# A change to a kernel

A Trainium2 kernel in Tile for eight cores. Each change is traced through the code before it is run; then its result is given, and at the end why.

## The inputs

From the reference program:

~~~python
kernel_name = 'mk_flamingo_gated_d1_seqx_r4_4d35fd'
~~~

The reference program's inputs, by name, type and shape, before any split over the cores:

~~~text
x: bfloat16 [16, 128, 512]
ctx_2048: bfloat16 [16, 128, 512]
g_xattn: bfloat16 [1]
g_ffn: bfloat16 [1]
L0_ffn_w_router: bfloat16 [512, 16]
L0_ffn_w_gate: bfloat16 [16, 512, 256]
L0_ffn_w_up: bfloat16 [16, 512, 256]
L0_ffn_w_down: bfloat16 [16, 256, 512]
L0_ffn_w_sh_gate: bfloat16 [512, 1408]
L0_ffn_w_sh_up: bfloat16 [512, 1408]
L0_ffn_w_sh_down: bfloat16 [1408, 512]
L0_ffn_w_sh_expert_gate: bfloat16 [512, 1]
~~~

## The kernel

This version passes the check below.

~~~python
import concourse.bass as bass
import concourse.tile as tile
from concourse import mybir
from concourse.libnrt import PhysicalAddress, get_dma_mask_from_physical, logical_to_physical_core_id
from concourse.masks import make_identity
BF = mybir.dt.bfloat16
F32 = mybir.dt.float32
I32 = mybir.dt.int32
ALU = mybir.AluOpType
ACT = mybir.ActivationFunctionType
GROUP = [list(range(8))]
NB, P, M = 2, 128, 512
E, F, SF = 16, 256, 1408
KT = 4
NSF = SF // 128
EPS = 1e-5
HM = 256
C = 96
NT = E * C // 128
ORDER = [4 * q + k for q in range(E // 4) for k in (3, 0, 1, 2)]
SAFE = 72.0
T = NB * P
MAGIC = 0x5F3759DF - (2 << 23)
def input_shard_spec():
    ax = ("core_a", "core_b", "hbm")
    return {"x": (ax, None, None), "ctx_2048": (ax, None, None)}
def kernel(tc, ins, outs):
    nc = tc.nc
    out = outs[0]
    mult, add, sub = ALU.mult, ALU.add, ALU.subtract
    with (
        tc.sbuf_pool(name="wts", bufs=1) as wp,
        tc.sbuf_pool(name="cst", bufs=1) as cp,
        tc.sbuf_pool(name="work", bufs=2) as kp,
        tc.psum_pool(name="ps", bufs=1) as pp,
        tc.manual_schedule(engines={mybir.EngineType.PE}),
    ):
        cnt = [0]
        def flat(ap):
            return ap.rearrange("p o m -> p (o m)")
        def bank(i, shape, dt=F32):
            cnt[0] += 1
            return pp.tile(shape, dt, name=f"bk{cnt[0]}", offset=2048 * i)
        xa = cp.tile([P, NB, M], BF, name="xa")
        x_sb = [xa[:, b] for b in range(NB)]
        c_sb = [cp.tile([P, M], BF, name=f"c{b}") for b in range(NB)]
        gates = cp.tile([P, 2], BF, name="gates")
        wr = cp.tile([P, KT, 17], BF, name="wr")
        for b in range(NB):
            nc.sync.dma_start(out=x_sb[b], in_=ins["x"][b])
            nc.scalar.dma_start(out=c_sb[b][:], in_=ins["ctx_2048"][b])
        nc.sync.dma_start(out=gates[:, 0:1], in_=ins["g_xattn"].rearrange("(o k) -> o k", o=1).broadcast_to([P, 1]))
        nc.sync.dma_start(out=gates[:, 1:2], in_=ins["g_ffn"].rearrange("(o k) -> o k", o=1).broadcast_to([P, 1]))
        nc.sync.dma_start(out=wr[:, :, 0:16], in_=ins["L0_ffn_w_router"].rearrange("(k p) e -> p k e", p=P))
        nc.sync.dma_start(out=wr[:, :, 16:17], in_=ins["L0_ffn_w_sh_expert_gate"].rearrange("(k p) e -> p k e", p=P),
                          allow_slow_non_contiguous=True)
        wsgu = wp.tile([P, 2, KT, SF], BF, name="wsgu", tag="wsgu")
        wsd = wp.tile([P, NSF, M], BF, name="wsd", tag="wsd")
        nc.sync.dma_start(out=wsgu[:, 0], in_=ins["L0_ffn_w_sh_gate"].rearrange("(k p) f -> p k f", p=P))
        nc.sync.dma_start(out=wsgu[:, 1], in_=ins["L0_ffn_w_sh_up"].rearrange("(k p) f -> p k f", p=P))
        nc.sync.dma_start(out=wsd[:], in_=ins["L0_ffn_w_sh_down"].rearrange("(k p) f -> p k f", p=P))
        wg = wp.tile([P, E, KT, F], BF, name="wg")
        wu = wp.tile([P, E, KT, F], BF, name="wu")
        wd = wp.tile([P, E, 2, M], BF, name="wd")
        for e in ORDER:
            nc.sync.dma_start(out=wg[:, e], in_=ins["L0_ffn_w_gate"][e].rearrange("(k p) f -> p k f", p=P))
            nc.sync.dma_start(out=wu[:, e], in_=ins["L0_ffn_w_up"][e].rearrange("(k p) f -> p k f", p=P))
            nc.sync.dma_start(out=wd[:, e], in_=ins["L0_ffn_w_down"][e].rearrange("(k p) f -> p k f", p=P))
        warm = cp.tile([P, 1], F32, name="warm")
        nc.vector.memset(warm[:], 0.0)
        nc.scalar.activation(warm[:], warm[:], ACT.Tanh)
        pidx = cp.tile([P, 1], I32, name="pidx")
        nc.gpsimd.iota(pidx[:], [[0, 1]], base=0, channel_multiplier=1)
        pbit = cp.tile([P, 1], I32, name="pbit")
        nc.vector.tensor_scalar(pbit[:], pidx[:], 16, None, op0=ALU.bitwise_and)
        masks = cp.tile([P, 2], F32, name="masks")
        mask = [masks[:, p:p + 1] for p in range(2)]
        nc.vector.tensor_scalar(mask[1], pbit[:], 1.0 / 16, None, op0=mult)
        lead = [nc.vector.tensor_scalar(mask[0], pbit[:], -1.0 / 16, 1.0, op0=mult, op1=add)]
        nhalf = cp.tile([P, 1], F32, name="nhalf")
        nc.gpsimd.memset(nhalf[:], -0.5)
        onea = cp.tile([P, 2, 32], BF, name="onea")
        ones = [onea[:, p] for p in range(2)]
        vta = cp.tile([P, 2, NB, KT, 4, 32], BF, name="vta")
        vt = [[vta[:, p, b] for p in range(2)] for b in range(NB)]
        ident = cp.tile([P, P], BF, name="ident")
        make_identity(nc, ident[:])
        for p in range(2):
            nc.gpsimd.memset(ones[p], 0.0)
            nc.gpsimd.memset(ones[p][:, 16 * p:16 * p + 16], 1.0)
        for p in range(2):
            nc.gpsimd.memset(vt[0][p], 0.0)
        tg = cp.tile([P, 2], F32, name="tg")
        tgh = cp.tile([P, 1], F32, name="tgh")
        pows = []
        def rsqrt(var, tag):
            ve = kp.tile([P, 1], F32, name="ve" + tag)
            nc.vector.tensor_scalar(ve[:], var, EPS, None, op0=add)
            rs = kp.tile([P, 1], F32, name="rs" + tag)
            pows.append(nc.gpsimd.tensor_tensor(rs[:], ve[:], nhalf[:], op=ALU.pow))
            return rs
        qa = cp.tile([P, NB, M], BF, name="qa")
        q = [qa[:, b] for b in range(NB)]
        kma = cp.tile([P, 2, NB, M], BF, name="kma")
        km = [[kma[:, p, b] for p in range(2)] for b in range(NB)]
        kone = [None]
        def behind(inst, other):
            tc.add_manual_dep(inst.ins, other.ins.name,
                              mybir.DependencyInfo(mybir.DependencyClass.NoSync, mybir.DependencyReason.DATA),
                              reason="order of the queue")
        def prep(b):
            st = kp.tile([P, 6], F32, name="sta")
            first = nc.vector.bn_stats(st[:], x_sb[b])
            behind(first, lead[0])
            mv = kp.tile([P, 2], F32, name="mva")
            nc.vector.bn_aggr(mv[:], st[:])
            rs = rsqrt(mv[:, 1:2], "a")
            k0 = nc.vector.tensor_scalar(km[b][0], c_sb[b][:], mask[0], None, op0=mult)
            lead[0] = nc.vector.tensor_scalar(q[b], x_sb[b], mv[:, 0:1], rs[:], op0=sub, op1=mult)
            behind(k0, first if b == 0 else lead[0])
            k1 = nc.vector.tensor_scalar(km[b][1], c_sb[b][:], mask[1], None, op0=mult)
            behind(k1, lead[0])
            kone[0] = k1
        def vprep(b):
            tp = bank(7, [P, KT, 4, 32], BF)
            for n in range(KT):
                nc.tensor.transpose(tp[:, n].rearrange("p a b -> p (a b)"), c_sb[b][:, n * P:(n + 1) * P], ident[:])
            for p in range(2):
                lead[0] = nc.vector.tensor_copy(vt[b][p][:, :, :, 16 * p:16 * p + 16], tp[:, :, :, 16 * p:16 * p + 16])
                behind(lead[0], kone[0])
        x1a = cp.tile([P, NB, M], F32, name="x1a")
        x1 = [x1a[:, b] for b in range(NB)]
        xna = cp.tile([P, NB, M], BF, name="xna")
        xn = [xna[:, b] for b in range(NB)]
        xnT = cp.tile([P, KT, T], BF, name="xnT")
        sta = cp.tile([P, NB, 2, 6], F32, name="sta2")
        ok = cp.tile([1, 1], I32, name="ok")
        okf = cp.tile([1, 1], F32, name="okf")
        hblk = cp.tile([P, 8], BF, name="hblk")
        bq = cp.tile([P, NB, 2], F32, name="bq")
        def bounds(b):
            for j, t in enumerate((q[b], c_sb[b][:])):
                behind(nc.vector.tensor_reduce(bq[:, b, j:j + 1], t, axis=mybir.AxisListType.X, op=ALU.max,
                                               apply_absolute_value=True), kone[0])
        def decide(bk):
            pr = kp.tile([P, NB], BF, name="bpr")
            nc.vector.scalar_tensor_tensor(pr[:], bq[:, :, 0], 0.25, bq[:, :, 1], op0=mult, op1=mult)
            ps = bank(bk, [1, NB, 8])
            for b in range(NB):
                nc.tensor.matmul(ps[:, b], lhsT=pr[:, b:b + 1], rhs=hblk[:], start=True, stop=True)
            mx = kp.tile([1, 1], F32, name="bmx")
            nc.vector.tensor_reduce(mx[:], ps[:].rearrange("p a b -> p (a b)"), axis=mybir.AxisListType.X, op=ALU.max)
            nc.vector.tensor_scalar(okf[:], mx[:], SAFE, None, op0=ALU.is_le)
            nc.vector.tensor_copy(ok[:], okf[:])
        pairs = [(b, h, p, n) for b in range(NB) for h in range(2) for p in range(2) for n in range(2)]
        sbank = [0]
        exps = []
        def emit_s(pr):
            b, h, p, npair = pr
            res = []
            for gp in range(2):
                ps = bank(2 * (sbank[0] % 3), [P, 2, M])
                sbank[0] += 1
                for n2 in range(2):
                    n = 2 * npair + n2
                    for j in range(2):
                        g = 2 * gp + j
                        nc.tensor.matmul(ps[:, j, n2 * HM:(n2 + 1) * HM],
                                         lhsT=km[b][p][32 * g:32 * g + 32, n * P:(n + 1) * P],
                                         rhs=q[b][32 * g:32 * g + 32, h * HM:(h + 1) * HM], start=True, stop=True)
                pt = kp.tile([P, 2, M], BF, name="pt", tag="pt", bufs=4)[:]
                exps.append(nc.scalar.activation(pt, ps[:], ACT.Exp, scale=0.25))
                res.append(pt)
            return res
        ab = {}
        def emit_pv(pr, pts):
            b, h, p, npair = pr
            if p == 0 and npair == 0:
                ab[0] = bank(6, [P, 2, HM])
            for k in (1, 0):
                for n2 in range(2):
                    n = 2 * npair + n2
                    for g in range(4):
                        w = vt[b][p][:, n, g, :] if k == 0 else ones[p]
                        nc.tensor.matmul(ab[0][32 * g:32 * g + 32, k, :], lhsT=w,
                                         rhs=pts[g // 2][:, g % 2, n2 * HM:(n2 + 1) * HM],
                                         start=(k == 1 and p == 0 and n == 0), stop=(p == 1 and n == KT - 1),
                                         tile_position=(0, 32 * g), skip_group_check=True)
        def post_half(b, h):
            cols = slice(h * HM, (h + 1) * HM)
            post_core([ab[0][:, k] for k in range(2)], x_sb[b][:, cols], x1[b][:, cols], sta[:, b, h], b == NB - 1 and h == 1)
        def post_core(acc, xc, x1c, stc, last):
            if last:
                o, sm = acc
            else:
                sb = kp.tile([P, 2, HM], F32, name="sb", bufs=1)
                nc.vector.tensor_copy(sb[:], ab[0][:])
                o, sm = sb[:, 0], sb[:, 1]
            tt = kp.tile([P, HM], F32, name="tt", tag="tt", bufs=1)
            nc.vector.transpose(tt[:], sm)
            rc = kp.tile([P, 8, 2], F32, name="rc")
            nc.vector.reciprocal(rc[:], tt[:].rearrange("p (b s r) -> p b s r", b=8, s=2)[:, :, :, 0])
            r2 = kp.tile([P, 8, 2, 16], F32, name="r2", tag="r2", bufs=1)
            nc.vector.tensor_scalar(r2[:], rc[:].unsqueeze(3).broadcast_to([P, 8, 2, 16]), tg[:, 0:1], None, op0=mult)
            rr = kp.tile([P, HM], F32, name="rr", tag="tt", bufs=1)
            nc.vector.transpose(rr[:], r2[:].rearrange("p b s r -> p (b s r)"))
            on = kp.tile([P, HM], F32, name="on", tag="r2", bufs=1)
            nc.vector.tensor_tensor(on[:], o, rr[:], op=mult)
            nc.vector.tensor_tensor(x1c, on[:], xc, op=add)
            nc.vector.bn_stats(stc, x1c)
        done = {}
        def post_norm(b):
            done[b] = norm_core(sta[:, b], x1[b], xn[b])
        def norm_core(st, x1b, xnb):
            mv = kp.tile([P, 2], F32, name="mvf")
            aggr = nc.vector.bn_aggr(mv[:], st)
            rs = rsqrt(mv[:, 1:2], "f")
            return aggr, nc.vector.tensor_scalar(xnb, x1b, mv[:, 0:1], rs[:], op0=sub, op1=mult)
        def post_tr(b, bk):
            tr_core([xn[b][:, k * P:(k + 1) * P] for k in range(KT)], xnT[:, :, b * P:(b + 1) * P], bk)
        def tr_core(xk, xt, bk):
            tp = bank(bk, [P, KT, P], BF)
            for k in range(KT):
                nc.tensor.transpose(tp[:, k], xk[k], ident[:])
            nc.vector.tensor_copy(xt, tp[:])
        comba = cp.tile([P, NB, E], BF, name="comba")
        comb = [comba[:, b] for b in range(NB)]
        msk = [cp.tile([P, E], BF, name=f"msk{b}") for b in range(NB)]
        pma = cp.tile([P, NB, E], BF, name="pma")
        pms = [pma[:, b] for b in range(NB)]
        good = cp.tile([1, 1], I32, name="good")
        G = [cp.tile([P, NT, P], BF, name=f"G{b}") for b in range(NB)]
        Gw = [cp.tile([P, NT, P], BF, name=f"Gw{b}") for b in range(NB)]
        GT = cp.tile([P, NB, NT, P], BF, name="GT")
        def parts(t):
            t4 = t[:].rearrange("p (q k) c -> p q k c", q=4)
            return t4[:, :, :, 0:C], t4[:, :, :, C:P]
        def spread(v):
            v4 = v.rearrange("p (q k) -> p q k", q=4)
            return (v4[:, :, 0:3].unsqueeze(3).broadcast_to([P, 4, 3, C]),
                    v4[:, :, 3:4].unsqueeze(3).broadcast_to([P, 4, 3, 32]))
        def slots(b, e):
            q, k = divmod(e, 4)
            return G[b][:, 3 * q + k, 0:C] if k < 3 else G[b][:, 3 * q:3 * q + 3, C:P]
        gatea = cp.tile([P, NB], F32, name="gatea")
        gate = [gatea[:, b:b + 1] for b in range(NB)]
        def router(b, bk):
            return route_core([xnT[:, k, b * P:(b + 1) * P] for k in range(KT)], msk[b][:], comb[b], gate[b], bk)
        def route_core(xt, mskb, combb, gateb, bk):
            lg = bank(bk, [P, 17])
            for k in range(KT):
                nc.tensor.matmul(lg[:], lhsT=xt[k], rhs=wr[:, k, :], start=k == 0, stop=k == KT - 1)
            ls = kp.tile([P, 17], F32, name="ls")
            nc.vector.tensor_copy(ls[:], lg[:])
            m8 = kp.tile([P, 8], F32, name="m8")
            nc.vector.max(m8[:], ls[:, 0:16])
            nc.vector.tensor_scalar(mskb, ls[:, 0:16], m8[:, 3:4], None, op0=ALU.is_ge)
            nm = kp.tile([P, 1], F32, name="nm")
            nc.vector.tensor_scalar(nm[:], m8[:, 0:1], -1.0, None, op0=mult)
            ex = kp.tile([P, 16], F32, name="ex")
            nc.scalar.activation(ex[:], ls[:, 0:16], ACT.Exp, bias=nm[:])
            th = kp.tile([P, 1], F32, name="th")
            nc.scalar.activation(th[:], ls[:, 16:17], ACT.Tanh, scale=0.5)
            def weights():
                em = kp.tile([P, 16], F32, name="em")
                es = kp.tile([P, 1], F32, name="es")
                nc.vector.scalar_tensor_tensor(em[:], ls[:, 0:16], m8[:, 3:4], ex[:], op0=ALU.is_ge, op1=mult, accum_out=es[:])
                er = kp.tile([P, 1], F32, name="er")
                nc.vector.reciprocal(er[:], es[:])
                nc.vector.tensor_scalar(combb, em[:], er[:], tgh[:], op0=mult, op1=mult)
                g1 = kp.tile([P, 1], F32, name="g1")
                nc.vector.tensor_scalar(g1[:], th[:], 1.0, 0.5, op0=add, op1=mult)
                nc.vector.tensor_scalar(gateb, g1[:], tgh[:], None, op0=mult)
            return weights
        def positions(b, bk):
            ps2 = bank(bk, [P, 2 * E])
            ps = ps2[:, 0:E]
            nc.tensor.matmul(ps, lhsT=ustr[:], rhs=msk[b][:], start=True, stop=b == 0)
            if b == 1:
                nc.tensor.matmul(ps, lhsT=uall[:], rhs=msk[0][:], start=False, stop=True)
                for b2 in range(NB):
                    nc.tensor.matmul(ps2[0:1, E:2 * E], lhsT=uall[:, 0:1], rhs=msk[b2][:], start=b2 == 0, stop=b2 == 1)
            pm = pms[b]
            nc.vector.scalar_tensor_tensor(pm, msk[b][:], -128.0, ps, op0=mult, op1=add)
            if b == 1:
                cm = kp.tile([1, 1], F32, name="cm")
                nc.vector.tensor_reduce(cm[:], ps2[0:1, E:2 * E], axis=mybir.AxisListType.X, op=ALU.max)
                nc.vector.tensor_scalar(good[:], cm[:], float(C), okf[:], op0=ALU.is_le, op1=mult)
            at = (iot[:].unsqueeze(1).unsqueeze(1).broadcast_to([P, 4, 3, C]),
                  iot[:].rearrange("p (k c) -> p k c", k=3).unsqueeze(1).broadcast_to([P, 4, 3, 32]))
            def onehot(q, n):
                r = slice(q, q + n)
                return [nc.vector.tensor_tensor(o[:, r], v[:, r], i[:, r], op=ALU.is_equal)
                        for o, v, i in zip(parts(G[b]), spread(pm), at)]
            return onehot
        def weigh(b, q, n):
            r = slice(q, q + n)
            return [nc.gpsimd.tensor_tensor(o[:, r], g[:, r], v[:, r], op=mult)
                    for o, g, v in zip(parts(Gw[b]), parts(G[b]), spread(comb[b]))]
        def gtrans(b, hf, bk):
            n = NT // 2
            tp = bank(bk, [P, n, P], BF)
            for t in range(n):
                nc.tensor.transpose(tp[:, t], Gw[b][:, n * hf + t, :], ident[:])
            nc.any.tensor_copy(GT[:, b, n * hf:n * hf + n, :], tp[:])
        def gather(n):
            e = ORDER[n]
            ps = bank(4 + n % 2, [P, KT, C])
            for k in range(KT):
                for b in range(NB):
                    o = ps[:, k] if e % 4 < 3 else ps[:, k].rearrange("p (a c) -> p a c", a=3)
                    nc.tensor.matmul(o, lhsT=xn[b][:, k * P:(k + 1) * P], rhs=slots(b, e), start=b == 0, stop=b == 1)
            xg = kp.tile([P, KT, C], BF, name="xg", bufs=3)
            nc.vector.tensor_copy(xg[:], ps[:])
            return xg
        def glu(act, gps, ups, shape, tag, idle=False):
            th = kp.tile(shape, BF, name="th" + tag, tag="th" + tag)
            tanh = nc.scalar.activation(th[:], gps, ACT.Tanh, scale=0.5)
            sg = kp.tile(shape, BF, name="sg" + tag, tag="sg" + tag)
            if idle == "pool":
                behind(tanh, exps[-1])
                nc.scalar.activation(th[:], th[:], ACT.Copy, bias=1.0)
                nc.gpsimd.tensor_tensor(sg[:], th[:], gps, op=mult)
                nc.gpsimd.tensor_tensor(act, sg[:], ups, op=mult)
                return
            stt = nc.vector.scalar_tensor_tensor(sg[:], th[:], 1.0, gps, op0=add, op1=mult)
            if idle:
                behind(stt, done[1][0])
                us = kp.tile(shape, BF, name="us" + tag, tag="us" + tag)
                nc.scalar.copy(us[:], ups)
                nc.gpsimd.tensor_tensor(act, sg[:], us[:], op=mult)
            else:
                nc.vector.tensor_tensor(act, sg[:], ups, op=mult)
        sacts = {}
        def sh_gu(i0, nf, b, bk, idle=False):
            gu = bank(bk, [P, 2, nf, P])
            for w in range(2):
                for f in range(nf):
                    i = i0 + f
                    for k in range(KT):
                        nc.tensor.matmul(gu[:, w, f], lhsT=wsgu[:, w, k, i * P:(i + 1) * P],
                                         rhs=xnT[:, k, b * P:(b + 1) * P], start=k == 0, stop=k == KT - 1)
            if idle == "raw":
                rw = kp.tile([P, 2, nf, P], BF, name="rw", tag="rw", bufs=3)
                copies.append(nc.vector.tensor_copy(rw[:], gu[:]))
                return lambda: sh_act(i0, nf, b, rw, "pool")
            sh_act(i0, nf, b, gu, idle)
        def sh_act(i0, nf, b, gu, idle=False):
            a = kp.tile([P, nf, P], BF, name=f"ash{nf}", tag=f"ash{nf}", bufs=(1, 7)[nf - 1])
            glu(a[:], gu[:, 0], gu[:, 1], [P, nf, P], f"s{nf}", idle)
            for f in range(nf):
                sacts[i0 + f, b] = a[:, f]
        def sh_down(i0, nf, b, acc):
            for i in range(i0, i0 + nf):
                nc.tensor.matmul(acc[:], lhsT=sacts[i, b], rhs=wsd[:, i, :], start=i == 0, stop=i == NSF - 1)
        def sh_add(b, acc):
            nc.vector.scalar_tensor_tensor(x1[b], acc[:], gate[b], x1[b], op0=mult, op1=add)
        ustr = cp.tile([P, P], BF, name="ustr")
        uall = cp.tile([P, P], BF, name="uall")
        iot = cp.tile([P, C], BF, name="iot")
        prep(0)
        pend = None
        wts0 = [None]
        raws, copies, hot0 = [], [], []
        def mid(i):
            if i == 1:
                prep(1)
                for p in range(2):
                    nc.gpsimd.memset(vt[1][p], 0.0)
                nc.gpsimd.memset(ustr[:], 1.0)
                nc.gpsimd.affine_select(out=ustr[:], in_=ustr[:], pattern=[[1, P]], compare_op=ALU.is_gt,
                                        fill=0.0, base=0, channel_multiplier=-1)
                nc.gpsimd.memset(uall[:], 1.0)
                nc.gpsimd.memset(hblk[:], 1.0)
                nc.gpsimd.affine_select(out=hblk[:], in_=hblk[:], pattern=[[-16, 8]], compare_op=ALU.is_ge,
                                        fill=0.0, base=0, channel_multiplier=1)
                nc.gpsimd.affine_select(out=hblk[:], in_=hblk[:], pattern=[[16, 8]], compare_op=ALU.is_ge,
                                        fill=0.0, base=15, channel_multiplier=-1)
                nc.gpsimd.iota(iot[:], [[1, C]], base=-128, channel_multiplier=0, allow_small_or_imprecise_dtypes=True)
                behind(nc.scalar.activation(tg[:], gates[:], ACT.Tanh), exps[0])
                behind(nc.vector.tensor_scalar(tgh[:], tg[:, 1:2], 0.5, None, op0=mult), kone[0])
            elif i == 2:
                bounds(0)
                bounds(1)
                vprep(1)
            elif i == 3:
                decide(7)
            elif i == 8:
                post_norm(0)
            elif i == 11:
                post_tr(0, 7)
            elif i == 12:
                wts0[0] = router(0, 7)
            elif i == 13:
                wts0[0]()
                hot0.append(positions(0, 7))
                raws.append(sh_gu(0, 2, 0, 2 * (sbank[0] % 3), "raw"))
                sbank[0] += 1
            elif i == 14:
                raws.append(sh_gu(2, 2, 0, 7, "raw"))
            elif i == 15:
                raws.append(sh_gu(4, 2, 0, 7, "raw"))
        for i, pr in enumerate(pairs):
            pts = emit_s(pr)
            if i == 0:
                vprep(0)
            else:
                emit_pv(*pend)
                if pend[0][2:] == (1, 1):
                    post_half(pend[0][0], pend[0][1])
            mid(i)
            pend = (pr, pts)
        emit_pv(*pend)
        post_half(1, 1)
        post_norm(1)
        sacc = [None, None]
        sacc[0] = bank(0, [P, M])
        for j in range(4):
            for hot in hot0[0](j, 1):
                behind(hot, copies[1])
        for f in raws:
            f()
        sh_gu(6, 2, 0, 2, True)
        sh_gu(8, 2, 0, 3, True)
        sh_down(0, 4, 0, sacc[0])
        sh_gu(10, 1, 0, 4, True)
        post_tr(1, 7)
        sh_down(4, 2, 0, sacc[0])
        wts1 = router(1, 6)
        sh_down(6, 2, 0, sacc[0])
        sh_gu(0, 2, 1, 2, True)
        wts1()
        sh_gu(2, 2, 1, 3, True)
        positions(1, 7)(0, 4)
        for j in range(4):
            for w in weigh(0, j, 1):
                behind(w, pows[-1])
        weigh(1, 0, 4)
        sh_down(8, 3, 0, sacc[0])
        sh_add(0, sacc[0])
        sacc[1] = bank(1, [P, M])
        sh_gu(4, 2, 1, 6)
        sh_gu(6, 2, 1, 2)
        sh_down(0, 2, 1, sacc[1])
        sh_gu(8, 2, 1, 3)
        sh_down(2, 4, 1, sacc[1])
        goodr = nc.values_load(good[:], min_val=0, max_val=1,
                              skip_runtime_bounds_check_because="a comparison result is 0 or 1")
        xgs = {0: gather(0)}
        sh_gu(10, 1, 1, 3)
        sh_down(6, 2, 1, sacc[1])
        xgs[1] = gather(1)
        def ex_gu(n, xg):
            e = ORDER[n]
            gu = bank(2 + n % 2, [P, 2, 2, C])
            for w, W in ((0, wg), (1, wu)):
                for f in range(2):
                    for k in range(KT):
                        nc.tensor.matmul(gu[:, w, f], lhsT=W[:, e, k, f * P:(f + 1) * P], rhs=xg[:, k, :],
                                         start=k == 0, stop=k == KT - 1)
            a = kp.tile([P, 2, C], BF, name="aex", bufs=3)
            glu(a[:], gu[:, 0], gu[:, 1], [P, 2, C], "e")
            return a
        def ex_down(n, a):
            e = ORDER[n]
            ps = bank(6 + n % 2, [C, M])
            for f in range(2):
                nc.tensor.matmul(ps[:], lhsT=a[:, f, :], rhs=wd[:, e, f, :], start=f == 0, stop=f == 1)
            q, k = divmod(e, 4)
            if k < 3:
                nc.scalar.copy(ytile(3 * q + k)[0:C], ps[:])
            else:
                for j in range(3):
                    nc.scalar.copy(ytile(3 * q + j)[C:P], ps[32 * j:32 * j + 32])
        def ytile(t):
            if t // 2 not in ys:
                ys[t // 2] = kp.tile([P, 2, M], BF, name="y", tag="pt" if t < 8 else "y", bufs=4 if t < 8 else 2)
            return ys[t // 2][:, t % 2]
        def rebuild():
            srow = [kp.tile([P, 1], F32, name=f"srow{p}", bufs=1) for p in range(2)]
            lowb = kp.tile([P, 1], I32, name="lowb", bufs=1)
            nc.vector.tensor_scalar(lowb[:], pidx[:], 15, None, op0=ALU.bitwise_and)
            for p in range(2):
                nc.vector.tensor_scalar(srow[p][:], lowb[:], 1.5, mask[1 - p], op0=ALU.is_le, op1=mult)
            zero = Gw[1][:, 0]
            qp = Gw[1][:, 4:12].rearrange("p (s k) c -> p s (k c)", s=2)
            pts = [G[j][:].rearrange("p e c -> p (e c)")[:, 0:2 * M].rearrange("p (a m) -> p a m", a=2) for j in range(2)]
            kb = Gw[0][:, 0:8].rearrange("p (s k) c -> p s (k c)", s=2)
            qst = Gw[0][:, 8:12].rearrange("p a c -> p (a c)")
            kst, qm = Gw[1][:, 1], Gw[1][:, 3]
            vst = Gw[1][:, 2:3].rearrange("p a (g c) -> p a g c", g=4)
            ost = kp.tile([P, 32], BF, name="ost", bufs=1)
            nc.vector.memset(zero, 0.0)
            nc.gpsimd.memset(GT[:], 0.0)
            nc.gpsimd.memset(pma[:], 0.0)
            for t in range(0, NT, 2):
                ytile(t)
                nc.gpsimd.memset(ys[t // 2][:], 0.0)
            nc.tensor.matmul(accs[0][:], lhsT=zero, rhs=x_sb[0][:, 0:HM], start=True, stop=True)
            with tc.For_i(0, NB) as b:
                ob = bass.ds(b, 1)
                nc.gpsimd.tensor_copy(kb, kma[:, :, ob, :].rearrange("p s o m -> p s (o m)"))
                with tc.For_i(0, KT) as mt:
                    cm = bass.ds(mt * P, P)
                    nc.gpsimd.tensor_copy(qm, flat(qa[:, ob, cm]))
                    for p in range(2):
                        nm = kp.tile([P, 4, 2, 16], BF, name="nmx", bufs=1)
                        nc.vector.memset(nm[:], 0.0)
                        for gp in range(2):
                            ps = bank(2 + 2 * gp, [P, 2, M])
                            for j in range(2):
                                r = slice(64 * gp + 32 * j, 64 * gp + 32 * j + 32)
                                nc.tensor.matmul(ps[:, j], lhsT=qm[r], rhs=kb[r, p], start=True, stop=True)
                            mx = kp.tile([P, 2], F32, name="tmx")
                            nc.vector.tensor_reduce(mx[:], ps[:], axis=mybir.AxisListType.X, op=ALU.max)
                            hi, lo = (nm[:, 2 * gp:2 * gp + 2, 1 - p, c] for c in range(2))
                            nc.vector.tensor_scalar(hi, mx[:], -1.0, None, op0=mult)
                            nc.vector.scalar_tensor_tensor(lo, mx[:], -1.0, hi, op0=mult, op1=sub)
                        tp = bank(6, [P, P], BF)
                        nc.tensor.transpose(tp[:], nm[:].rearrange("p a b c -> p (a b c)"), ident[:])
                        nc.vector.scalar_tensor_tensor(qp[:, p, cm], qm, mask[p], tp[:], op0=mult, op1=add)
                for p in range(2):
                    nc.vector.tensor_scalar(flat(kma[:, p, ob, :]), flat(kma[:, p, ob, :]), srow[p][:], None, op0=add)
                av = [bank(6 + k, [P, M]) for k in range(2)]
                for k in range(2):
                    nc.tensor.matmul(av[k][:], lhsT=zero, rhs=x_sb[0], start=True, stop=True)
                with tc.For_i(0, 2) as p:
                    op = bass.ds(p, 1)
                    nc.gpsimd.tensor_copy(qst, flat(qp[:, op, :]))
                    nc.gpsimd.tensor_copy(ost[:], flat(onea[:, op, :]))
                    with tc.For_i(0, KT) as n:
                        nc.gpsimd.tensor_copy(kst, kma[:, op, ob, bass.ds(n * P, P)].rearrange("p a b m -> p (a b m)"))
                        nc.gpsimd.tensor_copy(vst, vta[:, op, ob, bass.ds(n, 1)].rearrange("p a b n g c -> p (a b n) g c"))
                        for gp in range(2):
                            ps = bank(2 + 2 * gp, [P, 2, M])
                            for j in range(2):
                                r = slice(64 * gp + 32 * j, 64 * gp + 32 * j + 32)
                                nc.tensor.matmul(ps[:, j], lhsT=kst[r], rhs=qst[r], start=True, stop=True)
                            nc.scalar.activation(pts[gp], ps[:], ACT.Exp, scale=0.25)
                        for k in range(2):
                            for g in range(4):
                                nc.tensor.matmul(av[k][32 * g:32 * g + 32], lhsT=ost[:] if k else vst[:, 0, g, :], rhs=pts[g // 2][:, g % 2],
                                                 start=False, stop=True, tile_position=(0, 32 * g), skip_group_check=True)
                for h in range(2):
                    ch = slice(h * HM, (h + 1) * HM)
                    post_core([av[0][:, ch], av[1][:, ch]], flat(xa[:, ob, ch]), flat(x1a[:, ob, ch]),
                              flat(sta[:, ob, h]), True)
                x1b = flat(x1a[:, ob, :])
                norm_core(sta[:, ob].rearrange("p o a b -> p (o a) b"), x1b, flat(xna[:, ob, :]))
                xt = [xnT[:, k, bass.ds(b * P, P)] for k in range(KT)]
                tr_core([flat(xna[:, ob, k * P:(k + 1) * P]) for k in range(KT)], xnT[:, :, bass.ds(b * P, P)], 6)
                route_core(xt, msk[0][:], flat(comba[:, ob, :]), gatea[:, ob], 7)()
                acc = bank(1, [P, M])
                nc.tensor.matmul(acc[:], lhsT=zero, rhs=x_sb[0], start=True, stop=True)
                with tc.For_i(0, NSF) as i:
                    gu = bank(2, [P, 2, P])
                    for w in range(2):
                        for k in range(KT):
                            nc.tensor.matmul(gu[:, w], lhsT=wsgu[:, w, k, bass.ds(i * P, P)], rhs=xt[k], start=k == 0, stop=k == KT - 1)
                    a = kp.tile([P, 1, P], BF, name="ash1", tag="ash1", bufs=1)
                    glu(a[:, 0], gu[:, 0], gu[:, 1], [P, P], "s1")
                    nc.tensor.matmul(acc[:], lhsT=a[:, 0], rhs=flat(wsd[:, bass.ds(i, 1), :]), start=False, stop=True,
                                     skip_group_check=True)
                nc.vector.scalar_tensor_tensor(x1b, acc[:], gatea[:, ob], x1b, op0=mult, op1=add)
        def spill():
            cr = [kp.tile([P, E], F32, name=f"cr{b}", bufs=1) for b in range(NB)]
            for b in range(NB):
                nc.vector.scalar_tensor_tensor(cr[b][:], pms[b], float(C - 128), comb[b], op0=ALU.is_ge, op1=mult)
            with tc.For_i(0, E) as e:
                one = bass.ds(e, 1)
                a = []
                for f in range(2):
                    gu = bank(2 + f, [P, 2, T])
                    for w, W in ((0, wg), (1, wu)):
                        for k in range(KT):
                            nc.tensor.matmul(gu[:, w], lhsT=W[:, one, k, f * P:(f + 1) * P].rearrange("p o f -> p (o f)"),
                                             rhs=xnT[:, k, :], start=k == 0, stop=k == KT - 1)
                    a.append(kp.tile([P, 2, P], BF, name="ash2", tag="ash2", bufs=7)[:].rearrange("p a b -> p (a b)"))
                    glu(a[f], gu[:, 0], gu[:, 1], [P, T], "s2")
                for b in range(NB):
                    ps = bank(4 + b, [P, M])
                    for f in range(2):
                        nc.tensor.matmul(ps[:], lhsT=a[f][:, b * P:(b + 1) * P],
                                         rhs=wd[:, one, f, :].rearrange("p o f -> p (o f)"), start=f == 0, stop=f == 1)
                    nc.vector.scalar_tensor_tensor(x1[b], ps[:], cr[b][:, one], x1[b], op0=mult, op1=add)
        NP = 4
        accs = {}
        def combine(i, t0, t1):
            b, h = i // 2, i % 2
            if i not in accs:
                accs[i] = bank(i, [P, HM])
            for t in range(t0, t1):
                nc.tensor.matmul(accs[i][:], lhsT=GT[:, b, t, :], rhs=ytile(t)[:, h * HM:(h + 1) * HM], start=t == 0, stop=t >= t1 - 1,
                                 skip_group_check=True)
        acts, ys = {}, {}
        acts[0] = ex_gu(0, xgs[0])
        sh_down(8, 3, 1, sacc[1])
        sh_add(1, sacc[1])
        for n, e in enumerate(ORDER):
            if n + 2 < E:
                xgs[n + 2] = gather(n + 2)
            if n + 1 < E:
                acts[n + 1] = ex_gu(n + 1, xgs[n + 1])
            else:
                combine(0, 0, NT - 1)
            if 1 <= n <= 4:
                gtrans((n - 1) // 2, (n - 1) % 2, (n - 1) % 2)
            ex_down(n, acts[n])
        with tc.If(goodr == 0, preferred_fallthrough_block=False):
            okr = nc.values_load(ok[:], min_val=0, max_val=1,
                                 skip_runtime_bounds_check_because="a comparison result is 0 or 1")
            with tc.If(okr == 0):
                rebuild()
            spill()
        every = wp.tile([P, NP, 8, HM], BF, name="every", tag="wsgu")
        mine = wp.tile([P, NP, HM], BF, name="mine", tag="wsd")
        for i in range(NP):
            b, h = i // 2, i % 2
            combine(i, NT - 1 if i == 0 else 0, NT)
            nc.vector.tensor_tensor(mine[:, i], accs[i][:], x1[b][:, h * HM:(h + 1) * HM], op=add)
        ov = out.rearrange("(r b) p (h f) -> b h p r f", b=NB, h=2)
        with tc.collective(replica_groups=GROUP, shared_outs=[every[:]], sems=NP) as cc:
            for arm in tc.SwitchCoreId([mybir.EngineType.Pool, mybir.EngineType.SP]):
                me = arm.logical % 8
                base = arm.logical - me
                phys = [logical_to_physical_core_id(base + r, arm.node_id_4) for r in range(8)]
                if me == 0:
                    total = sum(bin(get_dma_mask_from_physical(phys[r], phys[0])).count("1") for r in range(1, 8))
                    cc.wait_entry_barrier(synchronizes=[])
                    for i in range(NP):
                        nc.sync.dma_start(out=ov[i // 2, i % 2, :, 0, :], in_=mine[:, i])
                        cc.wait_inc(cc.sems[i], total, acquire=[every[:, i]])
                        nc.sync.dma_start(out=ov[i // 2, i % 2, :, 1:8, :], in_=every[:, i, 1:8])
                else:
                    pa = PhysicalAddress.from_phys(phys[0], node_id=arm.node_id_4)
                    for i in range(NP):
                        cc.remote_dma(every[:, i, me], mine[:, i], remote_sem=cc.sems[i], pid=pa.pnc, routing_id=pa.rid,
                                      dma_engine_mask=get_dma_mask_from_physical(phys[me], phys[0]))
~~~

## The check

Each version is built for the chip and then run in the instruction-level simulator with its race detector on. The run must end, and the outputs must be finite and agree with the reference within bounds. A version can fail by a data race, a semaphore race, a deadlock, NaN or inf, wrong values, a read of memory that it has not written, or a refusal by the build. The simulator fills memory that was never written with NaN and refuses most reads of bytes that still belong to an earlier tile. Tile gives a tile its slot at its first write; tiles of one tag take their slots in the order in which the code first writes them, while other ready work may be reordered; a deadlock over slots is found when the kernel is built. The race detector takes semaphore waits and drains, with what follows from them, as order. Queue order serves between TensorE's matmuls and transposes, except in the row-tile case below; on another engine it does not order a compute instruction's write after an earlier compute instruction's read, whatever the distance. It also counts as data races, when nothing orders them, two engines on one PSUM bank and 32-partition quadrant, reads included; two matmuls from different row tiles of one tiling mode into one bank and quadrant; and two Pool instructions in which different Q7 cores both read or both write the same 16 partitions, the cores being counted from each operand's start partition. A wait on an engine's compute instruction covers its earlier compute instructions. Most reads of SBUF or PSUM bytes last written under another tensor's name are refused, padding included.

## Change 1, to the kernel above

~~~diff
--- before.py
+++ after.py
@@ -463,15 +463,23 @@
             return a
         def ex_down(n, a):
             e = ORDER[n]
+            q, k = divmod(e, 4)
+            if n == E - 1:
+                for h in range(2):
+                    cols = slice(h * HM, (h + 1) * HM)
+                    ps = bank(6 + h, [C, HM])
+                    for f in range(2):
+                        nc.tensor.matmul(ps[:], lhsT=a[:, f, :], rhs=wd[:, e, f, cols], start=f == 0, stop=f == 1)
+                    nc.scalar.copy(ytile(3 * q + k)[0:C, cols], ps[:])
+                return
             ps = bank(6 + n % 2, [C, M])
             for f in range(2):
                 nc.tensor.matmul(ps[:], lhsT=a[:, f, :], rhs=wd[:, e, f, :], start=f == 0, stop=f == 1)
-            q, k = divmod(e, 4)
             if k < 3:
                 nc.scalar.copy(ytile(3 * q + k)[0:C], ps[:])
             else:
                 for j in range(3):
-                    nc.scalar.copy(ytile(3 * q + j)[C:P], ps[32 * j:32 * j + 32])
+                    (nc.scalar.copy if j else nc.vector.tensor_copy)(ytile(3 * q + j)[C:P], ps[32 * j:32 * j + 32])
         def ytile(t):
             if t // 2 not in ys:
                 ys[t // 2] = kp.tile([P, 2, M], BF, name="y", tag="pt" if t < 8 else "y", bufs=4 if t < 8 else 2)
@@ -496,7 +504,8 @@
             for t in range(0, NT, 2):
                 ytile(t)
                 nc.gpsimd.memset(ys[t // 2][:], 0.0)
-            nc.tensor.matmul(accs[0][:], lhsT=zero, rhs=x_sb[0][:, 0:HM], start=True, stop=True)
+            for acc in accs.values():
+                nc.tensor.matmul(acc[:], lhsT=zero, rhs=x_sb[0][:, 0:HM], start=True, stop=True)
             with tc.For_i(0, NB) as b:
                 ob = bass.ds(b, 1)
                 nc.gpsimd.tensor_copy(kb, kma[:, :, ob, :].rearrange("p s o m -> p s (o m)"))
@@ -550,7 +559,7 @@
                 xt = [xnT[:, k, bass.ds(b * P, P)] for k in range(KT)]
                 tr_core([flat(xna[:, ob, k * P:(k + 1) * P]) for k in range(KT)], xnT[:, :, bass.ds(b * P, P)], 6)
                 route_core(xt, msk[0][:], flat(comba[:, ob, :]), gatea[:, ob], 7)()
-                acc = bank(1, [P, M])
+                acc = bank(4, [P, M])
                 nc.tensor.matmul(acc[:], lhsT=zero, rhs=x_sb[0], start=True, stop=True)
                 with tc.For_i(0, NSF) as i:
                     gu = bank(2, [P, 2, P])
@@ -583,10 +592,11 @@
                         nc.tensor.matmul(ps[:], lhsT=a[f][:, b * P:(b + 1) * P],
                                          rhs=wd[:, one, f, :].rearrange("p o f -> p (o f)"), start=f == 0, stop=f == 1)
                     nc.vector.scalar_tensor_tensor(x1[b], ps[:], cr[b][:, one], x1[b], op0=mult, op1=add)
-        NP = 4
-        accs = {}
+        PIECES = [(b, h) for h in range(2) for b in range(NB)]
+        NP = len(PIECES)
+        accs, done_to = {}, {}
         def combine(i, t0, t1):
-            b, h = i // 2, i % 2
+            b, h = PIECES[i]
             if i not in accs:
                 accs[i] = bank(i, [P, HM])
             for t in range(t0, t1):
@@ -603,9 +613,12 @@
                 acts[n + 1] = ex_gu(n + 1, xgs[n + 1])
             else:
                 combine(0, 0, NT - 1)
+                done_to[0] = NT - 1
             if 1 <= n <= 4:
                 gtrans((n - 1) // 2, (n - 1) % 2, (n - 1) % 2)
             ex_down(n, acts[n])
+        combine(1, 0, 6)
+        done_to[1] = 6
         with tc.If(goodr == 0, preferred_fallthrough_block=False):
             okr = nc.values_load(ok[:], min_val=0, max_val=1,
                                  skip_runtime_bounds_check_because="a comparison result is 0 or 1")
@@ -615,8 +628,8 @@
         every = wp.tile([P, NP, 8, HM], BF, name="every", tag="wsgu")
         mine = wp.tile([P, NP, HM], BF, name="mine", tag="wsd")
         for i in range(NP):
-            b, h = i // 2, i % 2
-            combine(i, NT - 1 if i == 0 else 0, NT)
+            b, h = PIECES[i]
+            combine(i, done_to.get(i, 0), NT)
             nc.vector.tensor_tensor(mine[:, i], accs[i][:], x1[b][:, h * HM:(h + 1) * HM], op=add)
         ov = out.rearrange("(r b) p (h f) -> b h p r f", b=NB, h=2)
         with tc.collective(replica_groups=GROUP, shared_outs=[every[:]], sems=NP) as cc:
@@ -628,9 +641,9 @@
                     total = sum(bin(get_dma_mask_from_physical(phys[r], phys[0])).count("1") for r in range(1, 8))
                     cc.wait_entry_barrier(synchronizes=[])
                     for i in range(NP):
-                        nc.sync.dma_start(out=ov[i // 2, i % 2, :, 0, :], in_=mine[:, i])
+                        nc.sync.dma_start(out=ov[PIECES[i]][:, 0, :], in_=mine[:, i])
                         cc.wait_inc(cc.sems[i], total, acquire=[every[:, i]])
-                        nc.sync.dma_start(out=ov[i // 2, i % 2, :, 1:8, :], in_=every[:, i, 1:8])
+                        nc.sync.dma_start(out=ov[PIECES[i]][:, 1:8, :], in_=every[:, i, 1:8])
                 else:
                     pa = PhysicalAddress.from_phys(phys[0], node_id=arm.node_id_4)
                     for i in range(NP):
~~~

### Trace

1. The diff, hunk by hunk.
- `ex_down`: `divmod` moves up. For n = 15 the output is split into two `[C, HM]` tiles in banks 6 and 7, with two ScalarE copies into `ytile(11)`. For k = 3 the j = 0 copy moves from ScalarE to VectorE.
- `rebuild`, first part: the zeroing matmul now loops over `accs.values()`.
- `rebuild`, shared expert: `acc` moves from bank 1 to bank 4.
- `PIECES` replaces `i // 2, i % 2`, giving (0,0), (1,0), (0,1), (1,1); a dict `done_to` is added.
- After the expert loop, `combine(1, 0, 6)` opens bank 1 before the `If`.
- The final loop starts from `done_to.get(i, 0)`.
- The output DMAs use `ov[PIECES[i]]`.

2. The last `ex_down`. `ORDER[15]` is 4·3+2 = 14, so q = 3, k = 2 and the target is `ytile(11)[0:96, cols]`; skipping the k = 3 branch is right. Is bank 6 free? n = 14 used bank 6 and n = 13 bank 7, each read by a `nc.scalar.copy`; the new tiles at the same offsets wait for those reads. `rhs=wd[:, e, f, cols]` is [128, 256], `a[:, f, :]` is [128, 96], and the output is 96 by 256 fp32, 1 KiB in one bank. Each bank holds one group, f = 0 starting and f = 1 stopping. Columns 0:256 and 256:512 are both written, and partitions 96 to 127 of t = 11 came from n = 12. No bytes of that tile stay unwritten.

3. The VectorE copy. For n = 0, e = 3: j = 0 reads `ps[0:32]` and writes `ytile(0)[96:128]`; ScalarE does j = 1 (`ps[32:64]`) and j = 2 (`ps[64:96]`). Do two engines collide in bank 6? They read quadrants 0, 1 and 2 respectively. The Trainium skill's PSUM page states that accesses to different quadrants of one bank may happen at the same time, so the pair is legal even unserialized. VectorE may read PSUM and write bf16 to SBUF; there is one tensor input, so the rule on two SBUF inputs in different quadrants is not touched.

4. Slots of tag `pt`. y0 (t = 0, 1), y1 (2, 3), y2 (4, 5) and y3 (6, 7) take four slots. First writes: y0 at n = 0 by VectorE, y1 at n = 0 j = 2 by ScalarE, y2 at n = 4 j = 1 by ScalarE, y3 at n = 8 j = 0 by VectorE. The code order is still y0, y1, y2, y3. Could mixed engines cycle? Each slot waits on PV matmuls issued before any expert matmul, and those depend on no y tile. No cycle.

5. Does ScalarE's j = 1 write into y0 have order against the PV reads of the old `pt` bytes, now that VectorE makes the first write? ScalarE's copy reads `ps`, so it waits for the `ex_down(0)` matmuls. These follow every PV matmul on the TensorE queue, and a wait on that engine's instruction covers its earlier ones. The same holds at n = 8 for y3. The write is ordered. The old bytes were written by ScalarE exps that those PV matmuls had waited for.

6. `combine(1, 0, 6)`. `PIECES[1]` is (1, 0): it reads `GT[:, 1, 0..5, :]` and `ytile(0..5)[:, 0:256]`. GT for b = 1, t 0 to 5 is made by `gtrans(1, 0, 0)` at n = 3. The y tiles 0 to 5 are complete after n = 7. Bank 1 was last used by `gtrans(1, 1, 1)` at n = 4, whose copy must finish before the new tile is written. t = 0 has `start=True`; t = 5 carries `stop`, which the PSUM page says has no observable effect on the bits.

7. Continuation. With `done_to[1]` = 6 the final `combine(1, 6, 12)` has `start=False` throughout, so it adds to the partial sum, provided nobody else starts a group in bank 1 meanwhile. `combine(0, 11, 12)` likewise. i = 2 and 3 begin at t = 0 in banks 2 and 3. Each t is counted once.

8. Is bank 1 touched inside the `If`? `spill` uses banks 2, 3, 4 and 5. `rebuild` uses `bank(2 + 2 * gp, [P, 2, M])`, that is 2–3 and 4–5, bank 6 for `tp`, 6 and 7 for `av`, 6 for `tr_core`, 7 for `route_core`, 2 for `gu`, and now 4 for `acc`. Banks 0 and 1 remain with `accs`, so no overlapping live tile makes a wait that cannot end.

9. Is bank 4 safe for `acc`? Its previous user within a trip is the gp = 1 score tile, read by Exp on ScalarE in the n loop. `acc`'s zero matmul waits for that tile's release, hence for the earlier row-tiled matmuls too. During `For_i(0, NSF)` only bank 2 is opened: `[P, 2, P]` fp32 is 1 KiB. On the next b trip the gp = 1 tile waits for the `scalar_tensor_tensor` that reads `acc`. `spill`'s `bank(4)` comes after that. The zero matmul sets the bits on all 512 columns, so the NSF matmuls with `start=False` add onto 0.

10. The rebuild result. At trace time `accs` holds 0 and 1, both `[P, HM]`, and the loop zeroes both after `nc.vector.memset(zero, 0.0)`. Would a stale partial sum survive? `start=True` over 256 columns overwrites it. GT and y are then zero, so the later combines add 0 and the result is x1 alone. The Pool memsets of GT and y follow TensorE reads from `combine(1, 0, 6)`; those are tracked tile accesses, so a wait is generated. `x_sb[0]` is finite. In `rebuild` the loop name `acc` is later reassigned; nothing reads it in between.

11. `spill` alone changes only x1; the partial sums in banks 0 and 1 omit nothing and repeat nothing. `mine[:, i]` adds `x1[b]` after the `If`, columns by the new (b, h).

12. The exchange. Senders write `every[:, i, me]` from `mine[:, i]`, and core 0 stores piece i to `ov[b, h]`: `ov` has dims b h p r f, so the tuple gives p r f and `[:, 0, :]` or `[:, 1:8, :]` picks r. All cores use one `PIECES`. The four semaphores, totals and `acquire` ranges are unaltered, and the four pieces cover all (b, h) without repetition.

13. Weighing. The riskiest new access is the partial sum held in bank 1 across the `If`; `acc = bank(4, [P, M])` together with the zeroing loop closes it. The VectorE first write of y0 and y3 comes next, ordered by TensorE's queue. No fault was found, so the forecast is a pass.

Verdict before the run: it passes the check (chance of passing: 88 in 100).

### Result

The version passed the check.

## Why change 1 passed

A near version deadlocked:

~~~text
concourse.bass_interp.DeadlockException: Deadlock detected!
Tile bk127_2126 (needed by I-1950, BassTileLoopBlock from kernel.py::509) is waiting for a slot of tag 'offset=2048 bytes=2048 bufs=1 align_bytes=32' of pool 'ps' (bufs=1); all of that tag's slots are held by bk114_1916.
If the tiles on a line above must be live at the same time, raise bufs= for their tag or give some of them another tag.
If tiles on the same bytes must be live at the same time, give one of them other bytes, for example with offset= or a larger ring window.
[cut]
~~~

From that version to this one:

~~~diff
--- before.py
+++ after.py
@@ -560,5 +560,5 @@
                 tr_core([flat(xna[:, ob, k * P:(k + 1) * P]) for k in range(KT)], xnT[:, :, bass.ds(b * P, P)], 6)
                 route_core(xt, msk[0][:], flat(comba[:, ob, :]), gatea[:, ob], 7)()
-                acc = bank(1, [P, M])
+                acc = bank(4, [P, M])
                 nc.tensor.matmul(acc[:], lhsT=zero, rhs=x_sb[0], start=True, stop=True)
                 with tc.For_i(0, NSF) as i:
~~~

Opening piece 1 early is what could most easily have broken the build. `combine(1, 0, 6)` gives `accs[1]` its slot in bank 1 before the `If`, and the second half, `combine(i, done_to.get(i, 0), NT)`, comes after it, so bank 1 stays held across `rebuild()` and `spill()`.

The near version kept `acc = bank(1, [P, M])` in `rebuild`. Its message shows a tile needed by a loop block waiting for the slot at `offset=2048 bytes=2048`, which is bank 1, held by `bk114_1916`. `bank` numbers its tiles in the order of its calls (`bk{cnt[0]}`). Counted through the code, call 114 is the one in `combine(1, 0, 6)`, so the holder is `accs[1]`; call 127, thirteen calls later, is that `acc` in `rebuild`. The holder is released only after the `If`, which cannot finish before the loop gets its slot.

The rule comes from the message: one slot (`bufs=1`) cannot serve a tile live across a block and another first written inside it. `acc = bank(4, [P, M])` removes the second user; bank 4's last holder in a trip is a score tile that the Exp has already read. In the kernel before the change, `accs[1]` was first written after the `If`, so `bank(1, ...)` in `rebuild` was harmless. That deadlock yields no program for a chip.

The trace in hindsight. The forecast was right. Step 8 decided it: it listed every bank opened inside the `If` and found that "Banks 0 and 1 remain with `accs`", which is the condition the near version broke; step 9 then cleared bank 4. The pass settles for the build the slot order of `pt` with VectorE as first writer in step 4, and for the simulator the order of the writes in step 5; the pair reading different quadrants of bank 6 in step 3 drew no report. Whether the check's inputs enter `rebuild` is not printed, so the zeroing loop over `accs.values()` in step 10 rests on the code.

To carry over. When an accumulator is opened before a conditional block and finished after it, list every PSUM offset that the block's tiles take, rare fallback included: none may share the accumulator's single slot.
